# A change to a kernel

A Trainium2 kernel in raw Bass. Each change is traced through the code before it is run; then its result is given, and at the end why.

## The inputs

From the reference program:

~~~python
kernel_name = 'mk_flamingo_gated_d2_seqx_r4_20b055'
~~~

The reference program's inputs, by name, type and shape:

~~~text
x: float32 [8, 256, 512]
ctx_2048: float32 [8, 256, 512]
mask_SxS2_bc0: bool [256, 256]
mask_BxS2_bk0: bool [8, 256]
g_xattn: float32 [2]
g_ffn: float32 [2]
L0_xattn_Wq: float32 [512, 512]
L0_xattn_bq: float32 [512]
L0_xattn_Wk: float32 [128, 512]
L0_xattn_bk: float32 [128]
L0_xattn_Wv: float32 [128, 512]
L0_xattn_bv: float32 [128]
L0_xattn_Wo: float32 [512, 512]
L0_xattn_bo: float32 [512]
L0_ffn_w_fc: float32 [2048, 512]
L0_ffn_w_proj: float32 [512, 2048]
L1_xattn_Wq: float32 [512, 512]
L1_xattn_Wg: float32 [512, 512]
L1_xattn_bg: float32 [512]
L1_xattn_Wkv: float32 [1024, 512]
L1_xattn_Wo: float32 [512, 512]
L1_ffn_w12: float32 [8, 512, 512]
L1_ffn_w3: float32 [8, 512, 256]
L1_ffn_router_w: float32 [8, 512]
L1_ffn_expert_bias: float32 [8]
L1_ffn_sw1: float32 [2048, 512]
L1_ffn_sw2: float32 [2048, 512]
L1_ffn_sw3: float32 [512, 2048]
~~~

## The kernel

This version passes the check below. Parts that the changes do not touch are left out, as marked.

~~~python
from contextlib import ExitStack
import concourse.bass as bass
from concourse import mybir
F32 = mybir.dt.float32
F16 = mybir.dt.float16
U8 = mybir.dt.uint8
I32 = mybir.dt.int32
ALU = mybir.AluOpType
ACT = mybir.ActivationFunctionType
AX_X = mybir.AxisListType.X
P = 128
B, S, D = 8, 256, 512
# ... lines 13 to 15 left out
H0, G0, HD0 = 32, 8, 16
# ... lines 17 to 19 left out
FS, E, FR = 2048, 8, 256
TOP = 2
NT = (B * S * TOP - E) // P + E
CH = 256
# ... lines 24 to 34 left out
def flamingo(nc, a, out, phases="ABCD"):
    with ExitStack() as ctx:
        used = {}
        def sb(name, shape, dt=F32, stack=None):
            used[name] = used.get(name, 0) + 1
            name = name if used[name] == 1 else f"{name}_{used[name]}"
            return (stack or ctx).enter_context(nc.sbuf_tensor(name, shape, dt))
# ... lines 42 to 59 left out
        bank = [ctx.enter_context(nc.psum_tensor(f"bank{i}", [P, 512], F32)) for i in range(8)]
# ... lines 61 to 91 left out
        def three(out_ap, lhi, llo, rhi, rlo, first, last_one):
            nc.tensor.matmul(out_ap, lhi, rhi, start=first, stop=False)
# ... lines 94 to 105 left out
        l_ch, l_var, l_rstd, l_nm, l_half = (sem("l_" + n) for n in ("chain", "var", "rstd", "nmean", "half"))
# ... lines 107 to 127 left out
        def ln_moments(dve, kind, b):
# ... lines 129 to 137 left out
            nc.vector.tensor_scalar(n_ve[:, l % 2, :], n_mv[:, l % 2, :, 1], 1e-5, None, ALU.add).then_inc(l_var, 1)
# ... lines 139 to 142 left out
        def ln_mean(dve, kind, b):
            l = nth[(kind, b)]
            dve.wait_ge(l_rstd, l + 1)
            nc.vector.scalar_tensor_tensor(out=n_mean[:, l % 2, :], in0=n_mv[:, l % 2, :, 0], scalar=-1.0,
                                           in1=n_rstd[:, l % 2, :], op0=ALU.mult, op1=ALU.mult).then_inc(l_nm, 1)
# ... lines 148 to 228 left out
def phase_a(nc, a, env):
    sem, bank, bank16, X, ident, ident16, tg = (env[k] for k in (
        "sem", "bank", "bank16", "X", "ident", "ident16", "tg"))
# ... lines 232 to 235 left out
    def sb(name, shape, dt=F32):
        return env["sb"](name, shape, dt, stack=st)
    KV = G0 * HD0
    NEG, ONE = 3 * HD0, 3 * HD0 + 1
# ... lines 240 to 268 left out
    blow = sb("a_blow", [1, NB], F16)
    ones2 = sb("a_ones2", [2, P], F16)
    bias_of = {"q": slice(0, D), "kv": slice(D, D + 2 * KV), "o": slice(D + 2 * KV, NB)}
    madd = sb("a_madd", [P, 2, S], F16)
    maddT = sb("a_maddT", [P, 2, S], F16)
    pad = sb("a_pad", [P, 2, B, 2])
    qs = sb("a_qs", [P, 2, H0, STK], F16)
    qT = sb("a_qT", [P, 2, H0 // 2, S], F16)
    ks = sb("a_ks", [P, 2, G0, 3, STK], F16)
    kn, kp = ks[:, :, :, 0, :], ks[:, :, :, 1, :]
    kT = sb("a_kT", [P, 2, 2 * G0, S], F16)
    VW = 2 * HD0 + 1
    vv = sb("a_v", [P, 3, 2, G0, VW], F16)
    mx = sb("a_mx", [P, 2, 2, 2, H0 // 4])
    nmx = sb("a_nmx", [P, 2, 2, H0 // 2], F16)
    nT = sb("a_nT", [H0 // 2, 2, 2 * P], F16)
    NP = 4
# ... lines 286 to 298 stand in the diff
    x_in = [sem(f"n_x{i}") for i in range(3)]
    c_in = [sem(f"n_c{i}") for i in range(2)]
    w_in, o_in, g_tr, g_hi, g_lo = (sem("g_" + n) for n in ("in", "wo_in", "tr", "hi", "lo"))
    o_hi, o_lo, o_tp = (sem("o_" + n) for n in ("hi", "lo", "turned"))
    n_ch, n_var, n_rstd, n_nm, n_nrm, n_half = (sem("n_" + n) for n in (
        "chain", "var", "rstd", "nmean", "normed", "half"))
    c_hi, c_lo, c_wr, x_hi, x_lo = (sem("n_" + n) for n in ("chi", "clo", "cwritten", "xhi", "xlo"))
    c_tp = [sem(f"n_cturned{i}") for i in range(2)]
    x_tp = [sem(f"n_xturned{i}") for i in range(2)]
    s_in = [sem(f"t_in{i}") for i in range(NST)]
    t_use, t_mag, t_part, t_tot, t_red, t_ch = (sem("t_" + n) for n in (
        "use", "mag", "part", "tot", "red", "chain"))
    t_tp = [sem(f"t_turned{i}") for i in range(2)]
    NS = 2 * G0 * 2
    LAG = 3
    BST, BAV, BS, BM = 0, 2, 4, 6
    PQ, PK = (10, 14), (12, 16)
# ... lines 316 to 322 stand in the diff
    CUT_AT = [1, 6, 11, 17, 23, 28]
    LAST_AT = [1, 3, 5, 7, 9, 11, 13, 15, 17, 19, 21, 23, 25, 27]
    def which(m):
        u = m % 16
        return u // 8, 4 * (m // 16) + 2 * (u // 4 % 2) + u % 2, u // 2 % 2
    def summed(b, n):
        if b < 4 and n in SUM_AT:
            return 8 * b + SUM_AT.index(n)
    def cut_piece(b, n):
        if 4 <= b < 7 and n in CUT_AT:
            return 6 * (b - 4) + CUT_AT.index(n)
        if b == 7 and n in LAST_AT:
            return 18 + LAST_AT.index(n)
    def xt_count(f):
        return 64 * (f // 2 + f % 2)
    def ct_count(f):
        return 64 * (f // 2 + 1)
# ... lines 340 to 352 left out
    with nc.Block() as block:
        @block.sync
        def _(sp):
# ... lines 356 to 386 left out
            def place_maxima(b, h):
                sp.wait_ge(ev["nc"], 2 * b + h + 1)
                for half in range(2):
                    r = 4 * HD0 * half + NEG
                    sp.dma_start(qT[r:r + 1, b % 2, 8 * h:8 * h + 8, :], nT[8 * half:8 * half + 8, h, :])\
# ... lines 392 to 427 left out
            for b in range(B):
# ... lines 429 to 431 left out
                for n in range(NS):
# ... lines 433 to 452 left out
        def _(pe):
            pe.sem_inc(ev["AV"], 4)
            def wait(n, b, count=1, per=1):
                pe.wait_ge(ev[n], b * per + count)
# ... lines 457 to 464 left out
            def q_of(b, tt):
# ... lines 466 to 472 left out
                if tt == 0 and b >= 3:
                    wait("x0", b - 3)
                project(bank[BM][:, :], XTh, XTl, wqh, wql, b, tt, f"Q{tt}", "q")
            def kv_of(b, tt):
                if tt:
                    wait("lv0", b)
                else:
# ... lines 480 to 482 left out
                    if b >= 3:
                        wait("x1", b - 3)
# ... lines 485 to 508 left out
            def scores(b, par, m):
                tt, g, half = which(m)
                bk = bank[BS + m % 2]
                wait("M", b, m + 1, NS)
# ... lines 513 to 515 left out
                if half == 0:
                    nc.tensor.matmul(bk[:, :].rearrange("p (r k) -> p r k", r=2), ident16[:, :],
                                     madd[:, tt, :].unsqueeze(1).broadcast_to([P, 2, S]), start=True, stop=True)
                for r in range(2):
                    last = nc.tensor.matmul(bk[:, r * S:(r + 1) * S], qT[:, par, 2 * g + r, tt * P:(tt + 1) * P],
                                            kT[:, par, 2 * g + half, :], start=False, stop=True,
                                            skip_group_check=True)
                last.then_inc(ev["S"], 1)
            def turn_maxima(b, h):
                wait("nm", b, h + 1, 2)
                for tt in range(2):
                    last = nc.tensor.transpose(bank16(BM)[0:H0 // 2, tt * P:(tt + 1) * P], nmx[:, h, tt, :], ident16[:, :])
                last.then_inc(ev["nt"], 1)
            def turned_scores(b, par, n):
                g, half, kc = n // 4, n // 2 % 2, n % 2
                bk = bank[BST + n % 2]
                wait("E", b, n + 1, NS)
                if n % 16 == 0:
                    wait(f"ng{n // 16}", b, 32, 32)
                if half == 0:
                    nc.tensor.matmul(bk[:, :].rearrange("p (r k) -> p r k", r=2), ident16[:, :],
                                     maddT[:, kc, :].unsqueeze(1).broadcast_to([P, 2, S]), start=True, stop=True)
                nc.tensor.matmul(bk[:, :], kT[:, par, 2 * g + half, kc * P:(kc + 1) * P],
                                 qT[:, par, 2 * g:2 * g + 2, :].rearrange("p r q -> p (r q)"),
# ... lines 540 to 563 stand in the diff
                                                   ident[:, :])
                    last.then_inc(ev[f"To{tt}"], 1)
            def output(b, tt):
                if b == 0 and tt == 0:
                    pe.wait_ge(o_tp, 16 * 2 * KC)
                wait(f"lO{tt}", b)
                for k in range(KC):
                    env["three"](bank[BM + tt][:, :], oTh[:, tt, k, :], oTl[:, tt, k, :], woh[:, k, :], wol[:, k, :],
                                 k == 0, False)
                nc.tensor.matmul(bank[BM + tt][:, :], ones2[:, :], bias[:, bias_of["o"]], start=False,
                                 stop=True).then_inc(ev[f"O{tt}"], 1)
            for t in range(2):
                pe.wait_ge(n_nrm, t + 1)
                for k in range(KC):
                    last = nc.tensor.transpose(bank[t][:, k * P:(k + 1) * P], stage[:, t, k * P:(k + 1) * P], ident[:, :])
                last.then_inc(g_tr, 1)
            pe.wait_ge(w_in, 48)
# ... lines 581 to 610 left out
            for m in range(NS):
# ... lines 612 to 626 left out
            def body(b, par, more, more2):
# ... lines 628 to 632 left out
                for n in range(NS):
# ... lines 634 to 637 left out
                    if n >= LAG:
                        times_v(b, n - LAG)
                    elif b:
                        times_v(b - 1, NS + n - LAG)
# ... lines 642 to 655 left out
                    if b and n == OTURN:
# ... lines 657 to 659 left out
                        if b >= 2:
                            wait("x1", b - 2)
# ... lines 662 to 664 left out
                    if more and n == NEG0:
                        if more2:
                            wait("lq1", b + 2)
                        elif b:
                            wait("x0", b - 1)
# ... lines 670 to 682 left out
            for n in range(NS - LAG, NS):
# ... lines 684 to 688 left out
        def _(act):
            act.sem_inc(ev["E"], 2)
            def wait(n, b, count=1, per=1):
                act.wait_ge(ev[n], b * per + count)
            def high_q(b, tt):
# ... lines 694 to 696 left out
                nc.scalar.activation(qs[:, tt, :, 0:2 * HD0].rearrange("p h (r c) -> p h r c", r=2),
                                     bank[BM][:, :].rearrange("p (h c) -> p h c", h=H0).unsqueeze(2)
                                     .broadcast_to([P, H0, 2, HD0]), ACT.Copy, scale=HD0 ** -0.5)\
                  .then_inc(ev[f"hq{tt}"], 1)
            def high_kv(b, tt):
                wait(f"KV{tt}", b)
                if b:
                    wait("tk", b - 1, tt + 3, 4)
                k4 = bank[BM + 1][:, 0:KV].rearrange("p (g c) -> p g c", g=G0).unsqueeze(2).broadcast_to([P, G0, 2, HD0])
                p4, n4 = (t[:, tt, :, 0:3 * HD0].rearrange("p g (r c) -> p g r c", r=3)[:, :, 0:3:2, :] for t in (kp, kn))
                nc.scalar.activation(vv[:, b % 3, tt, :, 0:HD0], bank[BM + 1][:, KV:2 * KV].rearrange("p (g c) -> p g c", g=G0),
                                     ACT.Copy).then_inc(ev[f"hv{tt}"], 1)
                if b == 0:
                    act.wait_ge(k_ch, 2)
                nc.scalar.activation(ks[:, tt, :, 0:2, ONE], pad[:, tt, b:b + 1, :].broadcast_to([P, G0, 2]), ACT.Copy)
                nc.scalar.activation(p4, k4, ACT.Copy)
                nc.scalar.activation(n4, k4, ACT.Copy, scale=-1.0).then_inc(ev[f"hk{tt}"], 1)
            def take_maxima(b, h):
                wait("nt", b, h + 1, 2)
# ... lines 716 to 721 stand in the diff
                    nc.scalar.activation(oTh[:, tt], bank[BM + tt][:, :].rearrange("p (k c) -> p k c", k=KC), ACT.Copy)\
                      .then_inc(ev[f"hO{tt}"], 1)
            def normal(f, t):
                act.wait_ge(n_nm, f + 1)
                if f:
                    act.wait_ge(c_lo, 2 * f + 2)
                dst = fbuf[:, t, :] if f else stage[:, t, :]
                nc.scalar.activation(dst, X[:, 2 * f + t, :], ACT.Identity, bias=nmean[:, t:t + 1],
                                     scale=rstd[:, t:t + 1]).then_inc(n_nrm, 1)
            def absolute(i):
                act.wait_ge(s_in[i % NST], 16 * (i // NST) + 16)
                if i >= 2:
                    act.wait_ge(t_use, i - 1)
                nc.scalar.activation(tern[:, i % 2, :], stage[:, i % NST, :], ACT.Abs,
                                     accum_out=part[:, i:i + 1]).then_inc(t_use, 1)
            def sign(i):
                act.wait_ge(t_mag, i + 1)
# ... lines 739 to 745 left out
            nc.scalar.activation(bias[0:1, :], brow[:, :], ACT.Copy).then_inc(k_bhi, 1)
            normal(0, 0)
            normal(0, 1)
            for g in range(8):
# ... lines 750 to 755 left out
                    dst, src = wkvh[:, 2 * (g - 6):2 * (g - 6) + 2, :], bank[g][:, :].rearrange("p (k c) -> p k c", k=2)
                nc.scalar.activation(dst, src, ACT.Copy).then_inc(g_hi, 1)
            for tt in range(2):
                high_q(0, tt)
                high_kv(0, tt)
            normal(1, 0)
            normal(1, 1)
            for tt in range(2):
                high_q(1, tt)
                high_kv(1, tt)
            take_maxima(0, 0)
            normal(2, 0)
            normal(2, 1)
            take_maxima(0, 1)
            def body(b, par, more, more2):
                for n in range(NS):
                    wait("ST", b, n + 1, NS)
                    act.wait_ge(ev["AV"], b * NS + n + 1)
# ... lines 774 to 779 stand in the diff
                        sign(cut_piece(b, n))
                    if b and n == NEG1:
                        take_maxima(b, 1)
                    if b and n == OTURN:
                        high_output(b - 1)
                    if more and n == NEG0:
                        take_maxima(b + 1, 0)
                    if b + 3 < B and n in (11, 13):
                        normal(b + 3, (n - 11) // 2)
                    if not more2:
                        continue
                    for tt in range(2):
                        if n == PQ[tt] + 1:
                            high_q(b + 2, tt)
# ... lines 794 to 799 stand in the diff
            pool.sem_inc(ev["L"], 2)
            nc.gpsimd.memset(mhalf[:, :], -0.5).then_inc(n_half, 1)
            nc.gpsimd.memset(ones[:, :], 1.0).then_inc(n_half, 1)
            nc.gpsimd.memset(unround[:, :], -ROUND).then_inc(n_half, 1)
            pool.wait_ge(n_half, 3)
            def deviation(f):
                pool.wait_ge(n_var, f + 1)
                nc.gpsimd.tensor_tensor(rstd[:, :], ve[:, :], mhalf[:, :], ALU.pow).then_inc(n_rstd, 1)
            def ctx_high(f, t):
                pool.wait_ge(c_in[t], 16 * f + 16)
                if f >= 2:
                    pool.wait_ge(x_tp[(f - 1) % 2], xt_count(f - 1))
                elif f:
                    pool.wait_ge(c_tp[0], ct_count(0))
                    pool.wait_ge(c_wr, 64)
                nc.gpsimd.tensor_copy(fcut[:, t, 0, :], fbuf[:, t, :]).then_inc(c_hi, 1)
            def ctx_low(f, t):
# ... lines 817 to 851 left out
            FRONT = {2: (ctx_high, 0), 4: (ctx_low, 0), 7: (ctx_high, 1), 9: (ctx_low, 1),
                     14: (x_high, 0), 16: (x_low, 0), 19: (x_high, 1), 21: (x_low, 1)}
            def body(b, par, more, more2):
                for n in range(NS):
                    pool.wait_ge(ev["E"], b * NS + n + 3)
                    nc.gpsimd.tensor_tensor(pl[:, n % NP, :], prob[:, n % 2, :], ph[:, n % NP, :],
                                            ALU.subtract).then_inc(ev["L"], 1)
                    if b + 3 < B:
                        if n == 5:
                            deviation(b + 3)
                        if n in FRONT:
                            part_of, t = FRONT[n]
                            part_of(b + 3, t)
            bodies(body)
        @block.vector
        def _(dve):
            for n, credit in (("ON", 2), ("M", 2)):
# ... lines 869 to 875 stand in the diff
                if f < 3:
                    dve.wait_ge(x_in[f], 16)
                if f:
                    dve.wait_ge(n_nrm, 2 * f)
                for t in range(2):
                    last = nc.vector.bn_stats(stats[:, t, :], X[:, 2 * f + t, :])
                nlink(last)
                nc.vector.memset(hold[:, :], 0.0)
                for t in range(2):
                    last = nc.vector.bn_aggr(mv[:, t, :], stats[:, t, :])
                nlink(last)
                nc.vector.tensor_scalar(ve[:, :], mv[:, :, 1], 1e-5, None, ALU.add).then_inc(n_var, 1)
            def mean(f):
                dve.wait_ge(n_rstd, f + 1)
                nc.vector.scalar_tensor_tensor(out=nmean[:, :], in0=mv[:, :, 0], scalar=-1.0, in1=rstd[:, :],
                                               op0=ALU.mult, op1=ALU.mult).then_inc(n_nm, 1)
            def magnitude(i):
# ... lines 893 to 895 left out
                nc.vector.tensor_scalar(stage[:, l % NST, :], stage[:, l % NST, :], scale[:, 2 + m:3 + m], ROUND,
                                        ALU.mult, ALU.add).then_inc(t_mag, 1)
            def scales():
                dve.wait_ge(t_tot, 1)
                tlink(nc.vector.tensor_scalar(scale[:, 0:2], bank[BM + 1][:, 0:2], 1.0 / (F0 * D), None, ALU.mult))
                tlink(nc.vector.tensor_scalar(scale[:, 4:6], scale[:, 0:2], 1e-6, None, ALU.add))
                tlink(nc.vector.reciprocal(scale[:, 2:4], scale[:, 4:6]))
                nc.vector.tensor_tensor(scale[:, 6:7], scale[:, 1:2], tg[:, 2:3], ALU.mult).then_inc(t_red, 1)
            def low_q(b, tt):
                wait(f"hq{tt}", b)
                nc.vector.scalar_tensor_tensor(out=qs[:, tt, :, 2 * HD0:3 * HD0],
                                               in0=bank[BM][:, :].rearrange("p (h c) -> p h c", h=H0), scalar=HD0 ** -0.5,
                                               in1=qs[:, tt, :, 0:HD0], op0=ALU.mult, op1=ALU.subtract)\
                  .then_inc(ev[f"lq{tt}"], 1)
            def low_kv(b, tt):
                wait(f"hk{tt}", b)
                k3 = bank[BM + 1][:, 0:KV].rearrange("p (g c) -> p g c", g=G0)
                nc.vector.tensor_tensor(kn[:, tt, :, HD0:2 * HD0], kp[:, tt, :, 0:HD0], k3, ALU.subtract)
                nc.vector.tensor_tensor(kp[:, tt, :, HD0:2 * HD0], k3, kp[:, tt, :, 0:HD0],
                                        ALU.subtract).then_inc(ev[f"lk{tt}"], 1)
                wait(f"hv{tt}", b)
                nc.vector.tensor_tensor(vv[:, b % 3, tt, :, HD0 + 1:VW],
                                        bank[BM + 1][:, KV:2 * KV].rearrange("p (g c) -> p g c", g=G0),
                                        vv[:, b % 3, tt, :, 0:HD0], ALU.subtract).then_inc(ev[f"lv{tt}"], 1)
            def take(b, tt, h, what):
                dst, src, n, c = (qT, BM, "tq", "cq") if what == "q" else (kT, BM + 1, "tk", "ck")
                wait(n, b, 2 * h + tt + 1, 4)
                nc.vector.tensor_copy(dst[:, b % 2, 8 * h:8 * h + 8, tt * P:(tt + 1) * P],
                                      bank16(src).rearrange("p (j q) -> p j q", j=8)).then_inc(ev[c], 1)
            def maxima(b, m):
                tt, g, half = which(m)
                h = m // 16
                wait("S", b, m + 1, NS)
                nc.vector.tensor_reduce(mx[:, h, tt, half, 2 * (g % 4):2 * (g % 4) + 2],
                                        bank[BS + m % 2][:, :].rearrange("p (r k) -> p r k", r=2), AX_X, ALU.max)\
                  .then_inc(ev["M"], 1)
                if m % 16 == 15:
                    wait("M", b, m + 3, NS)
                    if b:
                        wait("nt", b - 1, h + 1, 2)
# ... lines 936 to 951 stand in the diff
                    wait(f"hO{tt}", b)
                    nc.vector.tensor_tensor(oTl[:, tt], bank[BM + tt][:, :].rearrange("p (k c) -> p k c", k=KC),
                                            oTh[:, tt], ALU.subtract).then_inc(ev[f"lO{tt}"], 1)
            def residual(b):
                for tt in range(2):
                    wait(f"O{tt}", b)
                    nc.vector.scalar_tensor_tensor(out=X[:, 2 * b + tt, :], in0=bank[BM + tt][:, :], scalar=tg[:, 0:1],
                                                   in1=X[:, 2 * b + tt, :], op0=ALU.mult, op1=ALU.add)\
                      .then_inc(ev[f"x{tt}"], 1)
            klink = Chain(dve, k_ch)
            nc.vector.memset(qs[:, :, :, :], 0.0)
            nc.vector.memset(ks[:, :, :, :, :], 0.0)
            klink(nc.vector.memset(mx[:, :, :, :, :], 0.0))
            nc.vector.memset(qs[:, :, :, ONE:ONE + 1], 1.0)
            nc.vector.memset(kp[:, :, :, NEG:NEG + 1], 1.0)
            nc.vector.memset(kn[:, :, :, NEG:NEG + 1], -1.0)
            nc.vector.memset(vv[:, :, :, :, HD0:HD0 + 1], 1.0)
# ... lines 969 to 985 left out
            nc.vector.tensor_scalar(padf[:, :], pad8[:, :], MASKED, None, ALU.mult).then_inc(k_pad, 1)
            nc.vector.tensor_scalar(madd[:, :, :], m8[:, :, :], MASKED, None, ALU.mult).then_inc(k_m, 1)
            dve.wait_ge(k_tr, 1)
            nc.vector.tensor_scalar(pad[:, :, :, 0], bank[0][:, 0:2 * B].rearrange("p (t b) -> p t b", t=2), -1.0, None,
                                    ALU.mult)
# ... lines 991 to 1002 left out
            for m in range(NS):
                if m == 4:
                    moments(2)
                if m == 8:
                    mean(2)
                if m in (4, 12):
                    low_q(1, m // 8)
                if m in (8, 16):
                    low_kv(1, m // 8 - 1)
                if m in (21, 25):
                    take(1, (m - 21) // 4, 0, "q")
                if m in (23, 27):
                    take(1, (m - 23) // 4, 0, "k")
                maxima(0, m)
            def body(b, par, more, more2):
                link = Chain(dve, ev["ch"], b * PER)
                if b == 4:
# ... lines 1020 to 1028 stand in the diff
                        residual(b - 1)
                    if b + 3 < B and n == 4:
                        moments(b + 3)
                    if b + 3 < B and n == 8:
                        mean(b + 3)
                    if cut_piece(b, n) is not None:
                        magnitude(cut_piece(b, n))
                    if more:
                        maxima(b + 1, n)
                        if TURN1 <= n < TURN1 + 4:
                            take(b + 1, (n - TURN1) // 2, 1, "qk"[(n - TURN1) % 2])
                    if not more2:
                        continue
                    for tt in range(2):
                        if n == PQ[tt] + 1:
                            low_q(b + 2, tt)
                        if n == PK[tt] + 1:
                            low_kv(b + 2, tt)
                    if TURN0 <= n < TURN0 + 4:
                        take(b + 2, (n - TURN0) // 2, 0, "qk"[(n - TURN0) % 2])
                old[0] = link
                if b == 3:
                    dve.wait_ge(t_use, NPIECE)
# ... lines 1052 to 1058 stand in the diff
def phase_b(nc, a, env):
    sem, bank, X, ident, tg = (env[k] for k in ("sem", "bank", "X", "ident", "tg"))
    wfc, wpj, scale, fx, fcut, cwh, cwl = (env[k] for k in ("wfc", "wpj", "scale", "fx", "fcut", "cwh", "cwl"))
    xch, xcl, CTh, CTl, c_ct, ctx_hi, ctx_lo = (env[k] for k in ("xch", "xcl", "CTh", "CTl", "c_ct", "ctx_hi", "ctx_lo"))
    st = ExitStack()
    def sb(name, shape, dt=F32):
        return env["sb"](name, shape, dt, stack=st)
    NH = F0 // D
    HC = F0 // P
    LEAD = 4
    XTh = sb("b_xTh", [P, KC, LEAD * P], F16)
    XTl = sb("b_xTl", [P, KC, LEAD * P], F16)
    fstats = sb("b_fstats", [P, LEAD, 6])
    fmv = sb("b_fmv", [P, LEAD, 2])
    fve = sb("b_fve", [P, LEAD, 2])
    frs = sb("b_frs", [P, LEAD, 2, 2])
    fq = sb("b_fq", [P, LEAD, 3])
# ... lines 1076 to 1095 left out
    b_mh, b_ch, f_var, f_rs, f_nm, f_xn, f_cl, f_hi, f_lo = (sem("bf_" + n) for n in (
        "half", "chain", "var", "rstd", "nmean", "normed", "clipped", "hi", "lo"))
# ... lines 1098 to 1104 left out
    with nc.Block() as block:
# ... lines 1106 to 1195 left out
        def _(act):
# ... lines 1197 to 1213 left out
            def high(n):
# ... lines 1215 to 1217 left out
                for g in range(NH):
                    cols = slice(g * D, (g + 1) * D)
                    nc.scalar.activation(hcut[:, n % 2, 0, cols], h32[:, n % 2, cols], ACT.Copy).then_inc(b_hi, 1)
            def high_weight(g):
                w, k = group(g)
                act.wait_ge(w_tr, g + 1)
                nc.scalar.activation(cwh[:, w, k, :], bank[6 + g % 2][:, :], ACT.Copy).then_inc(w_hi, 1)
# ... lines 1225 to 1317 left out
        def _(dve):
            link = Chain(dve, b_ch)
            def front_moments(f, v):
# ... lines 1321 to 1326 left out
                nc.vector.tensor_scalar(fve[:, s, v:v + 1], fmv[:, s, 1:2], (1e-5, 1e-6)[v], None,
                                        ALU.add).then_inc(f_var, 1)
            def front_mean(f, v):
                s = f % LEAD
                dve.wait_ge(f_rs, 2 * f + v + 1) if f >= LEAD else dve.wait_ge(f_rs, LEAD * v + f + 1)
                nc.vector.scalar_tensor_tensor(out=frs[:, s, v, 1:2], in0=fmv[:, s, 0:1], scalar=-1.0,
                                               in1=frs[:, s, v, 0:1], op0=ALU.mult, op1=ALU.mult).then_inc(f_nm, 1)
            def clip(x, q):
                link(nc.vector.tensor_reduce(q[:, 0:1], x, AX_X, ALU.max, apply_absolute_value=True))
                nc.vector.tensor_scalar(q[:, 1:2], q[:, 0:1], WITHIN, None, ALU.mult)
                link(nc.vector.tensor_scalar(q[:, 2:3], q[:, 0:1], -WITHIN, None, ALU.mult))
# ... lines 1338 to 1347 left out
            def moments(n):
                nc.vector.memset(hold[:, :], 0.0)
                link(nc.vector.bn_aggr(mv[:, n % 2, :], stats[:, n % 2, :, :].rearrange("p h s -> p (h s)")))
                nc.vector.tensor_scalar(ve[:, n % 2:n % 2 + 1], mv[:, n % 2, 1:2], 1e-6, None, ALU.add).then_inc(b_var, 1)
            def mean(n):
                dve.wait_ge(b_rs, n + 1)
                nc.vector.scalar_tensor_tensor(out=rs[:, n % 2, 1:2], in0=mv[:, n % 2, 0:1], scalar=-1.0,
                                               in1=rs[:, n % 2, 0:1], op0=ALU.mult, op1=ALU.mult).then_inc(b_nm, 1)
# ... lines 1356 to 1358 left out
            def result(n):
                dve.wait_ge(b_dn, n + 1)
                nc.vector.scalar_tensor_tensor(out=X[:, n, :], in0=bank[ACC + n % 2][:, :], scalar=scale[:, 6:7],
                                               in1=X[:, n, :], op0=ALU.mult, op1=ALU.add).then_inc(b_out, 1)
# ... lines 1363 to 1420 left out
def phase_c(nc, a, env):
    sem, bank, X, ident, tg = (env[k] for k in ("sem", "bank", "X", "ident", "tg"))
# ... lines 1423 to 1426 left out
    def sb(name, shape, dt=F32):
        return env["sb"](name, shape, dt, stack=st)
    WQ, WG, WK, WV, WO = range(5)
    GPH = P // HD1
    VW, AW = P + 1, P + GPH
# ... lines 1432 to 1436 left out
    vv = sb("c_v", [P, 2, KC, VW])
# ... lines 1438 to 1446 left out
    names = ("K0", "K1", "V0", "V1", "Q0", "Q1", "G0", "G1",
             "eK0", "eK1", "eQ0", "eQ1", "tG0", "tG1", "cV0", "cV1", "lG0", "lG1",
             "pK0", "pK1", "pQ0", "pQ1",
             "SUM", "mSUM", "ATT0", "ATT1", "fATT0", "fATT1", "OG0", "OG1", "hO", "lO", "tO0", "tO1", "O0", "O1",
             "X0", "X1", "ch")
    ev = {n: sem("c_" + n) for n in names}
# ... lines 1453 to 1459 left out
    with nc.Block() as block:
        @block.sync
        def _(sp):
            sp.dma_start(bg[:, :], env["row"](a["L1_xattn_bg"])).then_inc(c_in, 16)
            def turn_output(b):
                if b:
                    sp.wait_ge(ev["O1"], b)
# ... lines 1467 to 1507 left out
        def _(pool):
            nc.gpsimd.memset(vv[:, :, :, P:VW], 1.0).then_inc(c_one, 1)
# ... lines 1510 to 1530 left out
        def _(pe):
            pe.wait_ge(c_one, 1)
            def wait(n, b):
                pe.wait_ge(ev[n], b + 1)
# ... lines 1535 to 1550 left out
            for b in range(B):
# ... lines 1552 to 1564 left out
                for c in range(KC):
                    dst = bank[0][:, c * VW:(c + 1) * VW] if c < 3 else bank[1][:, 0:VW]
                    for tt in range(2):
                        last = nc.tensor.matmul(dst, kk[:, tt, c * P:(c + 1) * P], vv[:, tt, c, :], start=(tt == 0),
# ... lines 1569 to 1572 left out
                for half in range(2):
                    if b:
                        wait(f"X{half}", b - 1)
                    for oc in range(2):
                        o = (2 * half + oc) * P
                        for k in range(KC):
                            last = env["three"](bank[4 + half][:, oc * 2 * P:(oc + 1) * 2 * P],
                                                wh[:, WQ, k, o:o + P], wl[:, WQ, k, o:o + P],
                                                XTh[:, k, b % 2, :], XTl[:, k, b % 2, :], k == 0, k == KC - 1)
                    last.then_inc(ev[f"Q{half}"], 1)
# ... lines 1583 to 1595 left out
        def _(act):
            def step(n, b, dst, src, then, func=ACT.Copy, scale=1.0):
# ... lines 1598 to 1600 left out
            def high_output(b):
                for tt in range(2):
# ... lines 1603 to 1605 left out
                    nc.scalar.activation(ogc[:, tt, 0, :], og[:, tt, :], ACT.Copy).then_inc(ev["hO"], 1)
            for b in range(B):
# ... lines 1608 to 1613 left out
                step("V", b, lambda tt: vv[:, tt, :, 0:P], lambda tt: bank[2 + tt][:, :].rearrange("p (k c) -> p k c", k=KC),
# ... lines 1615 to 1625 left out
        def _(dve):
            link = Chain(dve, ev["ch"])
            def wait(n, b):
                dve.wait_ge(ev[n], b + 1)
            def phi(dst, e, src, n):
                link(nc.vector.tensor_scalar(e, e, 1.0, None, ALU.min))
                nc.vector.scalar_tensor_tensor(out=dst, in0=src, scalar=0.0, in1=e, op0=ALU.max,
                                               op1=ALU.add).then_inc(ev[n], 1)
            def result(b):
                for tt in range(2):
                    wait(f"O{tt}", b)
                    xt = X[:, 2 * b + tt, :]
                    nc.vector.scalar_tensor_tensor(out=xt, in0=bank[4 + tt][:, :], scalar=tg[:, 1:2], in1=xt,
                                                   op0=ALU.mult, op1=ALU.add).then_inc(ev[f"X{tt}"], 1)
            def keep_blocks():
                for c0, n, src in ((0, 3, bank[0][:, 0:3 * VW]), (3, 1, bank[1][:, 0:VW])):
                    s3 = src.rearrange("p (c w) -> p c w", c=n)
                    nc.vector.tensor_tensor(kv[:, c0:c0 + n, 0:P], s3[:, :, 0:P],
                                            blocks[:, :].unsqueeze(1).broadcast_to([P, n, P]), ALU.mult)
                    last = nc.vector.tensor_tensor(kv[:, c0:c0 + n, P:AW], s3[:, :, P:VW].broadcast_to([P, n, GPH]),
                                                   heads[:, :].unsqueeze(1).broadcast_to([P, n, GPH]), ALU.mult)
                last.then_inc(ev["mSUM"], 1)
            def attend(b, tt):
# ... lines 1649 to 1653 left out
                nc.vector.tensor_scalar(den[:, tt, 0:3 * GPH].rearrange("p (c h) -> p c h", c=3), a3[:, :, P:AW], 1e-6,
                                        None, ALU.add)
                link(nc.vector.tensor_scalar(den[:, tt, 3 * GPH:H1], a1[:, P:AW], 1e-6, None, ALU.add))
                link(nc.vector.reciprocal(den[:, tt, :], den[:, tt, :]))
                for c in range(3):
                    nc.vector.tensor_tensor(
                        og[:, tt, c * P:(c + 1) * P].rearrange("p (h c) -> p h c", h=GPH),
                        a3[:, c, 0:P].rearrange("p (h c) -> p h c", h=GPH),
                        den[:, tt, c * GPH:(c + 1) * GPH].unsqueeze(2).broadcast_to([P, GPH, HD1]), ALU.mult)
                wait(f"tG{tt}", b)
                nc.vector.tensor_scalar(gt[:, tt, :], gt[:, tt, :], 0.5, 0.5, ALU.mult, ALU.add)
                last = nc.vector.tensor_tensor(
                    og[:, tt, 3 * P:D].rearrange("p (h c) -> p h c", h=GPH),
                    a1[:, 0:P].rearrange("p (h c) -> p h c", h=GPH),
                    den[:, tt, 3 * GPH:H1].unsqueeze(2).broadcast_to([P, GPH, HD1]), ALU.mult)
                last.then_inc(ev[f"fATT{tt}"], 1)
                wait(f"fATT{tt}", b)
                nc.vector.tensor_tensor(og[:, tt, :], og[:, tt, :], gt[:, tt, :], ALU.mult).then_inc(ev[f"OG{tt}"], 1)
            link(nc.vector.reduce_sum(heads[:, :], ident[:, :].rearrange("p (h c) -> p h c", h=GPH), AX_X))
            link(nc.vector.tensor_copy(blocks[:, :].rearrange("p (h c) -> p h c", h=GPH),
                                       heads[:, :].unsqueeze(2).broadcast_to([P, GPH, HD1])))
            dve.wait_ge(c_in, 16)
            for b in range(B):
# ... lines 1677 to 1692 left out
                for tt in range(2):
                    wait(f"G{tt}", b)
                    nc.vector.tensor_tensor(gt[:, tt, :], bank[6 + tt][:, :], bg[:, :], ALU.add).then_inc(ev[f"lG{tt}"], 1)
# ... lines 1696 to 1701 left out
def phase_d(nc, a, env):
    sem, bank, X, ident, tg, three = (env[k] for k in ("sem", "bank", "X", "ident", "tg", "three"))
    XTh, XTl, whs, wls, whd, wld, rows = (env[k] for k in ("XTh", "XTl", "whs", "wls", "whd", "wld", "rows"))
    st = ExitStack()
    def sb(name, shape, dt=F32, stack=None):
        return env["sb"](name, shape, dt, stack=stack or st)
    HC = FR // P
    JC = CH // P
    NS = FS // CH
# ... lines 1711 to 1713 left out
    LAST = NS - 1
# ... lines 1715 to 1752 left out
    before = sb("r_before", [P, TILES, E], F32, rst)
# ... lines 1754 to 1779 left out
    r_in, r_wt, r_whi, r_wlo, r_lg, r_lt, r_turn, r_add, r_sig, r_ch, r_cst, r_one, r_msk, r_cnt, r_cut, r_hot, r_used, \
        r_who, r_done = (sem("r_" + n) for n in (
            "in", "wt", "whi", "wlo", "lg", "ltaken", "turned", "add", "sig", "ch", "const", "ones", "chosen",
# ... lines 1783 to 1808 left out
    for c in range(2, NS):
# ... lines 1810 to 1853 left out
    def act_step(act, s):
# ... lines 1855 to 1861 left out
        nc.scalar.activation(hh[:, s % 2, :], hid[:, s % 2, :], ACT.Copy).then_inc(d_hi, 1)
    def dve_hid(dve, s):
        dve.wait_ge(d_u, s + 1)
        dve.wait_ge(d_s, s + 1)
        nc.vector.tensor_tensor(hid[:, s % 2, :], hid[:, s % 2, :], bank[UP][:, :], ALU.mult).then_inc(d_hm, 1)
# ... lines 1867 to 1869 left out
    def dve_result(dve, n):
        dve.wait_ge(d_dn, (n + 1) * JC)
        for tt in range(TPB):
            xt = X[:, n % BPC * TPB + tt, :]
            last = nc.vector.scalar_tensor_tensor(out=xt, in0=bank[tt][:, :], scalar=tg[:, 3:4], in1=xt,
                                                  op0=ALU.mult, op1=ALU.add)
# ... lines 1876 to 1883 left out
    with nc.Block() as block:
# ... lines 1885 to 1961 left out
        def _(pe):
# ... lines 1963 to 2033 left out
            for s in range(NS * SPC):
# ... lines 2035 to 2065 left out
            pe_down(pe, NS * SPC - 1)
        @block.scalar
        def _(act):
            act.wait_ge(r_wt, 1)
            nc.scalar.activation(rwT[:, :, 0:E], bank[TR][:, 0:KC * E].rearrange("p (k e) -> p k e", k=KC),
                                 ACT.Copy).then_inc(r_whi, 1)
# ... lines 2072 to 2077 left out
            def routed_high(j):
# ... lines 2079 to 2081 left out
                nc.scalar.activation(hh[:, j % 2, 0:FR], bank[ETH + j % 2][:, 0:FR], ACT.Copy).then_inc(e_hi, 1)
            def routed_result(j):
# ... lines 2084 to 2086 left out
                nc.scalar.activation(y[:, j % YR, :], bank[EDN + j % 2][:, :], ACT.Copy).then_inc(e_y, 1)
            for s in range(NS * SPC):
# ... lines 2089 to 2097 left out
                if s < SPC and s % JC == JC - 1:
# ... lines 2099 to 2102 left out
                    nc.scalar.activation(lgT[:, t % 2, :], bank[LG][0:2 * E, :], ACT.Copy).then_inc(r_lt, 1)
# ... lines 2104 to 2107 left out
        def _(dve):
# ... lines 2109 to 2111 left out
            def add_logits():
# ... lines 2113 to 2115 left out
                nc.vector.tensor_tensor(rank[:, :, :], lg[:, :, 0:E], cmp_[:, :, :], ALU.add).then_inc(r_add, 1)
            def take_scores():
                dve.wait_ge(r_sig, 1)
                link(nc.vector.tensor_tensor(sel[:, :, :], sc[:, :, :],
                                             ebias[:, :].unsqueeze(1).broadcast_to([P, TILES, E]), ALU.add))
                link(nc.vector.memset(rank[:, :, :], 0.0))
            def compare(d):
                link(nc.vector.tensor_tensor(cmp_[:, :, 0:E - d], sel[:, :, 0:E - d], sel[:, :, d:E], ALU.is_ge))
                link(nc.vector.tensor_tensor(rank[:, :, d:E], rank[:, :, d:E], cmp_[:, :, 0:E - d], ALU.add))
                link(nc.vector.tensor_tensor(cmp_[:, :, 0:E - d], sel[:, :, d:E], sel[:, :, 0:E - d], ALU.is_gt))
                link(nc.vector.tensor_tensor(rank[:, :, 0:E - d], rank[:, :, 0:E - d], cmp_[:, :, 0:E - d], ALU.add))
            def choose():
                nc.vector.tensor_scalar(chosen[:, :, :], rank[:, :, :], TOP - 0.5, None, ALU.is_lt).then_inc(r_msk, 1)
                link(nc.vector.scalar_tensor_tensor(out=sel[:, :, :], in0=rank[:, :, :], scalar=TOP - 0.5,
                                                    in1=sc[:, :, :], op0=ALU.is_lt, op1=ALU.mult))
                link(nc.vector.reduce_sum(tot[:, :], sel[:, :, :], AX_X))
                link(nc.vector.tensor_scalar(tot[:, :], tot[:, :], 1e-9, None, ALU.add))
                link(nc.vector.reciprocal(inv[:, :], tot[:, :]))
                link(nc.vector.tensor_tensor(sel[:, :, :], sel[:, :, :],
                                             inv[:, :].unsqueeze(2).broadcast_to([P, TILES, E]), ALU.mult))
                link(nc.vector.tensor_scalar(sel[:, :, :], sel[:, :, :], tg[:, 3:4], None, ALU.mult))
                link(nc.vector.memset(before[:, 0, :], 0.0))
            here = bank[TR][:, TILES * E:2 * TILES * E].rearrange("p (t e) -> p t e", t=TILES)
            def prefix(t0, t1):
                dve.wait_ge(r_cnt, 1)
                for t in range(t0, t1):
                    link(nc.vector.tensor_tensor(before[:, t, :], before[:, t - 1, :], here[:, t - 1, :], ALU.add))
            def lay_out():
                link(nc.vector.tensor_tensor(count[:, :], before[:, TILES - 1, :], here[:, TILES - 1, :], ALU.add))
                link(nc.vector.tensor_scalar(count[:, :], count[:, :], 1.0 / P, None, ALU.mult))
                link(nc.vector.tensor_tensor(over[:, :, :], count[:, :].unsqueeze(2).broadcast_to([P, E, TILES]),
                                             stepf[:, 0:TILES].unsqueeze(1).broadcast_to([P, E, TILES]), ALU.is_gt))
                link(nc.vector.reduce_sum(tiles[:, :], over[:, :, :], AX_X))
                link(nc.vector.memset(start[:, 0:1], 0.0))
                for e in range(E):
                    link(nc.vector.tensor_tensor(start[:, e + 1:e + 2], start[:, e:e + 1], tiles[:, e:e + 1], ALU.add))
            def places():
                link(nc.vector.tensor_scalar(count[:, :], start[:, 0:E], float(P), None, ALU.mult))
                link(nc.vector.tensor_tensor(place[:, :, :], before[:, :, :],
                                             bank[TR][:, 0:TILES * E].rearrange("p (t e) -> p t e", t=TILES), ALU.add))
                link(nc.vector.tensor_tensor(place[:, :, :], place[:, :, :],
                                             count[:, :].unsqueeze(1).broadcast_to([P, TILES, E]), ALU.add))
            def slots(c):
                link(nc.vector.tensor_scalar(mask[:, :, :], rank[:, :, :], float(c), None, ALU.is_equal))
                link(nc.vector.tensor_tensor(cmp_[:, :, :], mask[:, :, :], place[:, :, :], ALU.mult))
                link(nc.vector.reduce_sum(slotf[:, c, :], cmp_[:, :, :], AX_X))
                link(nc.vector.tensor_tensor(cmp_[:, :, :], mask[:, :, :], sel[:, :, :], ALU.mult))
                link(nc.vector.reduce_sum(share[:, c, :], cmp_[:, :, :], AX_X))
            def owners():
                link(nc.vector.tensor_copy(slot[:, :, :], slotf[:, :, :]))
                link(nc.vector.tensor_tensor(past[:, :, :], stepf[0:1, 0:NT].unsqueeze(2).broadcast_to([1, NT, E]),
                                             start[0:1, 1:E + 1].unsqueeze(1).broadcast_to([1, NT, E]), ALU.is_ge))
# ... lines 2168 to 2170 left out
            def whereabouts():
                link(nc.vector.tensor_scalar(tile_of[:, :, :], slotf[:, :, :], 1.0 / P, 0.5 / P - 0.5, ALU.mult, ALU.add))
                link(nc.vector.tensor_scalar(tile_of[:, :, :], tile_of[:, :, :], ROUND, None, ALU.add))
                link(nc.vector.tensor_scalar(tile_of[:, :, :], tile_of[:, :, :], ROUND, None, ALU.subtract))
                link(nc.vector.scalar_tensor_tensor(out=row_of[:, :, :], in0=tile_of[:, :, :], scalar=-float(P),
                                                    in1=slotf[:, :, :], op0=ALU.mult, op1=ALU.add))
            def one_hot(n):
# ... lines 2178 to 2181 left out
                nc.vector.tensor_scalar(at_tile[:, n % NO, :], stepf[:, 0:NT], tile_of[:, c, t:t + 1], tokenf[:, t:t + 1],
                                        ALU.is_equal, ALU.mult).then_inc(r_hot, 1)
# ... lines 2184 to 2186 left out
            def combine(n):
# ... lines 2188 to 2191 left out
                nc.vector.scalar_tensor_tensor(out=X[:, t, :], in0=back[:, n % NB, :],
                                               scalar=share[:, n % TOP, t:t + 1],
                                               in1=X[:, t, :], op0=ALU.mult, op1=ALU.add).then_inc(c_x, 1)
            def finish(n):
                dve.wait_ge(d_dn, (n + 1) * JC)
                dve.wait_ge(c_x, TOP * TPB * (n % BPC + 1))
                for tt in range(TPB):
                    xt = X[:, n % BPC * TPB + tt, :]
                    nc.vector.scalar_tensor_tensor(out=xt, in0=bank[tt][:, :], scalar=tg[:, 3:4], in1=xt,
                                                   op0=ALU.mult, op1=ALU.add).then_inc(c_done, 1)
                dve.sem_inc(d_acc, 1)
            def routed_mul(j):
                dve.wait_ge(e_s, j + 1)
                nc.vector.tensor_tensor(hid[:, j % 2, 0:FR], hid[:, j % 2, 0:FR], bank[EUP + j % 2][:, FR:2 * FR],
                                        ALU.mult).then_inc(e_m, 1)
# ... lines 2207 to 2220 left out
            for s in range(NS * SPC):
# ... lines 2222 to 2268 left out
            finish(NS * BPC - 1)
# ... lines 2270 to 2290 left out
~~~

## The check

Each version is built for the chip and then run in the instruction-level simulator with its race detector on. The run must end, and the outputs must be finite and agree with the reference within bounds. A version can fail by a data race, a semaphore race, a deadlock, NaN or inf, wrong values, a read of memory that it has not written, or a refusal by the build. The simulator fills memory that was never written with NaN and refuses most reads of bytes that still belong to an earlier tile.

## Change 1, to the kernel above

~~~diff
--- before.py
+++ after.py
@@ -286,13 +286,15 @@
     prob = sb("a_prob", [P, 2, D])
     ph = sb("a_ph", [P, NP, D], F16)
     pl = sb("a_pl", [P, NP, D], F16)
-    rec = sb("a_rec", [P, 2, 2, 8])
+    rec = sb("a_rec", [P, 2, 2, 4])
+    oa = sb("a_oa", [P, 2, 2, 4, HD0])
+    ob = sb("a_ob", [P, 2, 2, 4, HD0])
     on = sb("a_on", [P, 2, 2, D])
     oTh = sb("a_oTh", [P, 2, KC, P], F16)
     oTl = sb("a_oTl", [P, 2, KC, P], F16)
     names = ("Q0", "Q1", "KV0", "KV1", "hq0", "hq1", "lq0", "lq1", "hk0", "hk1",
              "lk0", "lk1", "hv0", "hv1", "lv0", "lv1", "tq", "tk", "cq", "ck", "S", "M", "nm",
-             "nt", "nc", "ng0", "ng1", "ST", "E", "L", "AV", "ON", "To0", "To1", "hO0", "hO1", "lO0", "lO1", "O0", "O1", "x0", "x1", "ch")
+             "nt", "nc", "ng0", "ng1", "ST", "E", "L", "AV", "ON", "oc", "To0", "To1", "hO0", "hO1", "lO0", "lO1", "O0", "O1", "x0", "x1", "ch")
     ev = {n: sem("a_" + n) for n in names}
     k_in, k_ch, k_pad, k_tr, k_m = (sem("k_" + n) for n in ("in", "chain", "pad", "tr", "mask"))
     k_bin, k_bhi, k_blo, k_bias = (sem("k_" + n) for n in ("bias_in", "bias_hi", "bias_lo", "bias"))
@@ -316,7 +318,7 @@
     TURN0, TURN1 = 19, 0
     NEG0, NEG1 = 18, 4
     OTURN, OUT = 5, (7, 8)
-    NORM = LAG + 8
+    NORM = LAG + 5
     NPIECE = 32
     ROUND = 12582912.0
     SUM_AT = [1, 5, 9, 13, 17, 21, 25, 29]
@@ -540,24 +542,22 @@
                                  start=False, stop=True, skip_group_check=True).then_inc(ev["ST"], 1)
             def times_v(b, n):
                 g, half, kc = n // 4, n // 2 % 2, n % 2
-                if n % 8 == 0:
-                    wait("ON", b, g // 2 + 1, G0 // 2)
+                if n % 4 == 0:
+                    wait("ON", b, g + 1, G0)
                 wait("L", b, n + 3, NS)
-                into = bank[BAV + g // 2 % 2]
+                into = bank[BAV + g % 2]
                 for r in range(2):
                     for qt in range(2):
-                        c = (((qt * 2 + g % 2) * 2 + r) * 2 + half) * (HD0 + 1)
+                        c = ((qt * 2 + r) * 2 + half) * VW
                         q = slice((2 * r + qt) * P, (2 * r + qt + 1) * P)
-                        first = n % 8 == 0 and r == 0 and qt == 0
-                        nc.tensor.matmul(into[:, c:c + HD0 + 1], ph[:, n % NP, q], vv[:, b % 3, kc, g, 0:HD0 + 1],
+                        first = n % 4 == 0 and r == 0 and qt == 0
+                        nc.tensor.matmul(into[:, c:c + VW], ph[:, n % NP, q], vv[:, b % 3, kc, g, :],
                                          start=first, stop=False, skip_group_check=True)
-                        nc.tensor.matmul(into[:, c:c + HD0], ph[:, n % NP, q], vv[:, b % 3, kc, g, HD0 + 1:VW],
-                                         start=False, stop=False, skip_group_check=True)
                         last = nc.tensor.matmul(into[:, c:c + HD0 + 1], pl[:, n % NP, q], vv[:, b % 3, kc, g, 0:HD0 + 1],
                                                 start=False, stop=(kc == 1), skip_group_check=True)
                 last.then_inc(ev["AV"], 1)
             def turn_output(b):
-                wait("ON", b, G0 // 2 + 2, G0 // 2)
+                wait("ON", b, G0 + 2, G0)
                 for tt in range(2):
                     for k in range(KC):
                         last = nc.tensor.transpose(bank[BM + tt][:, k * P:(k + 1) * P], on[:, b % 2, tt, k * P:(k + 1) * P],
@@ -716,6 +716,13 @@
                 if b:
                     act.wait_ge(ev[f"ng{h}"], 32 * b)
                 nc.scalar.activation(nT[:, h, :], bank16(BM)[0:H0 // 2, 0:2 * P], ACT.Copy).then_inc(ev["nc"], 1)
+            def low_values(b, g):
+                wait("AV", b, 4 * g + 4 + NP, NS)
+                if G0 * b + g >= 2:
+                    act.wait_ge(ev["ON"], G0 * b + g + 1)
+                nc.scalar.activation(oa[:, g % 2], bank[BAV + g % 2][:, 0:8 * VW]
+                                     .rearrange("p (t h c) -> p t h c", t=2, h=4)[:, :, :, HD0 + 1:VW], ACT.Copy)\
+                  .then_inc(ev["oc"], 1)
             def high_output(b):
                 for tt in range(2):
                     wait(f"To{tt}", b)
@@ -774,6 +781,9 @@
                     wait("L", b, n + 1, NS)
                     nc.scalar.activation(ph[:, n % NP, :], bank[BST + n % 2][:, :], ACT.Exp)
                     nc.scalar.activation(prob[:, n % 2, :], bank[BST + n % 2][:, :], ACT.Exp).then_inc(ev["E"], 1)
+                    if n % 4 == (NORM - 1) % 4 and (b or n >= NORM - 1):
+                        g = G0 * b + (n + 1 - NORM) // 4
+                        low_values(g // G0, g % G0)
                     if summed(b, n) is not None:
                         absolute(summed(b, n))
                     if cut_piece(b, n) is not None:
@@ -794,6 +804,7 @@
                         if n == PK[tt] + 1:
                             high_kv(b + 2, tt)
             bodies(body)
+            low_values(B - 1, G0 - 1)
             high_output(B - 1)
         @block.gpsimd
         def _(pool):
@@ -869,7 +880,7 @@
                 dve.sem_inc(ev[n], credit)
             def wait(n, b, count=1, per=1):
                 dve.wait_ge(ev[n], b * per + count)
-            PER = G0 // 2
+            PER = G0
             nlink = Chain(dve, n_ch)
             tlink = Chain(dve, t_ch)
             def moments(f):
@@ -936,16 +947,17 @@
                     nc.vector.tensor_scalar(nmx[:, h, :, :].rearrange("p t e -> p (t e)"),
                                             mx[:, h].rearrange("p t e j -> p (t e j)"), -1.0, None, ALU.mult)\
                       .then_inc(ev["nm"], 1)
-            def normalise(link, b, p):
-                wait("AV", b, 8 * p + 8 + NP, NS)
-                wait("ON", b, p + 1, G0 // 2)
-                o = bank[BAV + p % 2][:, 0:16 * (HD0 + 1)].rearrange("p (t h c) -> p t h c", t=2, h=8)
-                link(nc.vector.reciprocal(rec[:, p % 2], o[:, :, :, HD0]))
-                if b >= 2 and p == 0:
+            def normalise(link, b, g):
+                wait("oc", b, g + 1, G0)
+                wait("ON", b, g + 1, G0)
+                o = bank[BAV + g % 2][:, 0:8 * VW].rearrange("p (t h c) -> p t h c", t=2, h=4)
+                nc.vector.reciprocal(rec[:, g % 2], o[:, :, :, HD0])
+                link(nc.vector.tensor_tensor(ob[:, g % 2], o[:, :, :, 0:HD0], oa[:, g % 2], ALU.add))
+                if b >= 2 and g == 0:
                     wait("To1", b - 2)
-                nc.vector.tensor_tensor(on[:, b % 2, :, p * P:(p + 1) * P].rearrange("p t (h c) -> p t h c", h=8),
-                                        o[:, :, :, 0:HD0],
-                                        rec[:, p % 2].unsqueeze(3).broadcast_to([P, 2, 8, HD0]), ALU.mult)\
+                nc.vector.tensor_tensor(on[:, b % 2, :, 4 * HD0 * g:4 * HD0 * (g + 1)]
+                                        .rearrange("p t (h c) -> p t h c", h=4), ob[:, g % 2],
+                                        rec[:, g % 2].unsqueeze(3).broadcast_to([P, 2, 4, HD0]), ALU.mult)\
                   .then_inc(ev["ON"], 1)
             def low_output(b):
                 for tt in range(2):
@@ -1020,9 +1032,9 @@
                     scales()
                 for n in range(NS):
                     if b and n == 3:
-                        normalise(old[0], b - 1, G0 // 2 - 1)
-                    if n >= NORM and (n - NORM) % 8 == 0:
-                        normalise(link, b, (n - NORM) // 8)
+                        normalise(old[0], b - 1, G0 - 1)
+                    if n >= NORM and (n - NORM) % 4 == 0:
+                        normalise(link, b, (n - NORM) // 4)
                     if b and n == OTURN + 1:
                         low_output(b - 1)
                     if b and n == OUT[1] + 1:
@@ -1052,7 +1064,7 @@
                     nc.vector.reduce_sum(sums[:, :], part[:, :].rearrange("p (m u) -> p m u", m=2), AX_X).then_inc(t_part, 1)
             old = [None]
             bodies(body)
-            normalise(old[0], B - 1, G0 // 2 - 1)
+            normalise(old[0], B - 1, G0 - 1)
             low_output(B - 1)
             residual(B - 1)
     st.close()
~~~

### Trace

1. The diff, hunk by hunk.
 - `rec` shrinks to [P,2,2,4]; new SBUF tiles `oa` and `ob` are [P,2,2,4,16] F32; new semaphore `oc`.
 - `NORM` goes from `LAG + 8` (11) to `LAG + 5` (8).
 - `times_v`: groups of four n instead of eight, bank BAV + g % 2, regions of VW = 33 columns, and the separate low-value matmul is merged into a wide one. `turn_output` waits ON with per = G0.
 - ACT: new `low_values(b, g)` copies columns 17..32 of each region to `oa`, increments `oc`; called in the n loop and once after `bodies`.
 - DVE: `PER = G0`; `normalise` works per g from `oc`, using `rec`, `ob` and `on`.
 - DVE loop: `normalise(old[0], b - 1, G0 - 1)` at n == 3, otherwise every 4 n from NORM; final call with G0 - 1.

2. Shapes. 8 regions × 33 = 264 fp32 columns, or 1056 bytes, inside one 2 KiB bank. `c = ((qt*2 + r)*2 + half)*VW` agrees with the view `(t h c)`, t=2, h=4, c=33. The last region starts at 7*33 = 231 and ends at 264. The destination `4*HD0*g` = 64g, plus 16h with h = 2r + half, equals the former p*128 + (g%2)*64 + 16h. The layout holds.

3. Accumulation bits. At n=0 of a group, r=0, qt=0, `start=first` clears the bank's bits and writes columns 0..32. The next region's wide matmul finds clear bits and overwrites, then the `pl` matmul over 17 columns adds where bits are set. Do the half=1 regions, first reached at n=2, come out right? Their columns have had clear bits since the group's start, so they overwrite. The Trainium skill's PSUM page allows exactly this: first_mm only on the first matmul, disjoint columns afterwards. The three products ph·vhi, ph·vlo and pl·vhi remain, the second now in columns 17..32 and added by `ob`. Closed.

4. Operands. ACT reads PSUM fp32 and writes SBUF. DVE's add reads one PSUM tensor and one SBUF tensor, the multiply reads SBUF. Each instruction has at most one PSUM tensor input. `oa` and `ob` add 1024 bytes each per partition, while `rec` loses 64; growth is small.

5. ACT waits, with AV starting at 4. `low_values(b,g)` waits AV >= 32b + 4g + 8, which is times_v(4g+3) complete. At b=0, n=7: g=0, AV >= 8; the same iteration already waited AV >= n+1 = 8. At b=1, n=3: G = 8 + (-1) = 7, so (0,7), AV >= 36, equal to the loop's 32+3+1. No new block there. Calls per body: n=7,11,...,31 give g=0..6, and n=3 gives g=7 of the previous batch. All eight are covered, with (7,7) after the loop.

6. Does ACT overwrite `oa[G%2]` while DVE reads it? It waits ON >= G+1. With credit 2 and complete normalisation, that value means normalise(G-2) is done. ACT and DVE reads of the same bank are ordered by `oc`, since DVE waits oc >= G+1 before its reciprocal.

7. DVE loop trips, where NORM = 3 + 5 = 8. The condition `n >= NORM and (n - NORM) % 4 == 0` with n < 32 holds for n = 8, 12, 16, 20, 24, 28. These give `(n - NORM) // 4` = 0, 1, 2, 3, 4, 5. g=6 would need n=32, outside `range(NS)`. The call at n == 3 of the next body handles `G0 - 1` = 7. Is g=6 handled elsewhere? The printed hunk runs from the head of the n loop through the normalise calls, and the remainder of body up to `old[0] = link` and the tail are printed too; only g=7 appears. The old code had p=0,1,2 at n=11,19,27 and p=3 at n=3, all four. So now each batch gets seven normalisations instead of eight.

8. ON values for b=0. Credit 2 plus g=0..5 gives 8 at the end of body 0. PE times_v at n=28 (g=7) waits ON >= 8: met. ACT low_values(0,6) waits 7 and low_values(0,7) waits 8: both met. In body 1 at n=3 DVE runs normalise(0,7): oc >= 8 is met by ACT, ON >= 8 met, and ON becomes 9. times_v(1,0) waits ON >= 9: met. Until here nothing blocks, and the group 6 bank is reused only after ACT's read, ordered through oc and ON.

9. `turn_output(0)` now does `wait("ON", b, G0 + 2, G0)`: ON >= 10. ON stands at 9. The next increment is normalise(1,0), at DVE body 1, n=8. Can DVE reach n=8? At n = OTURN + 1 = 6 it runs `low_output(0)`, which waits `hO0` >= 1. `hO0` comes from ACT's `high_output(0)`, which waits `To0` >= 1. `To0` is incremented only in `turn_output(0)`, behind the ON >= 10 wait. The cycle is PE waiting ON, DVE waiting hO0, ACT waiting To0. The exact PE call line is left out, but the cycle holds wherever PE calls it, because the wait is inside `turn_output` and DVE's low_output precedes its n=8 normalise.

10. The chain count disagrees as well: `PER = G0` places body 1's link base at 8, while body 0 makes only 7 link calls. Chain's body is left out, so this is only a second sign of the same omission. Missing `on` columns 384..447 would also be unwritten, but the transposes that would read them lie behind the blocked wait.

11. Weighing. The wide matmul, the `oa` handoff and the bank reuse close. The missing g=6 normalisation is certain on every schedule and leaves ON one short at the first output turn, before any unwritten column can be read. The forecast is that PE, ACT and DVE stop for ever in body 1.

Verdict before the run: it deadlocks (chance of passing: 3 in 100).

### Result

The version deadlocked.

~~~text
DeadlockException: Deadlock detected!
simulate(): machine quiescent with 48 timeline(s) still parked — deadlock:
  core 0 I-1670: parked on SemWait { wait: SyncWait { sync_type: semaphore, id: 148, ant_name: Some("a_ON"), wait_mode: sem_ge_imm, wait_value: Some(10), wait_reg: None }, receive_overhead_ns: 29 }
  core 0 I-1690: parked on DeviceAcqu
~~~

## Trying a fix

Steps 7 to 9 found it: the printed park on a_ON with wait_value 10 is `turn_output(0)`, stuck at 9 because group 6 is never normalised. The other parked timelines are cut off. NORM must be at most 7; `LAG + 4` moves both engines' calls.

~~~diff
--- before.py
+++ after.py
@@ -319,5 +319,5 @@
     NEG0, NEG1 = 18, 4
     OTURN, OUT = 5, (7, 8)
-    NORM = LAG + 5
+    NORM = LAG + 4
     NPIECE = 32
     ROUND = 12582912.0
~~~

With NORM 7, DVE normalises groups 0 to 6 at n = 7 to 31 and group 7 at 3, so ON gains eight and PER fits. ACT copies at n = 6 to 30 and 2, each after its exponentials. Its AV wait is now one above the loop's, so it needs PE's `times_v(b, n - 3)` in the same iteration. A cycle through left-out PE lines, or a later fault so far hidden, is the remaining risk, and looks small. Chance of passing: 84 in 100.

The patched version passed the check.

The pass confirms that all eight groups are normalised and that ACT's copies, now one n earlier, cause no block here; it was not run on a chip. The patch cures the fault and keeps the regrouping. "NORM must be at most 7" is too strong: a call for group 6 at the next body's head would also supply it. Wait value 10 also fits `times_v(1, 4)`; that the park "is `turn_output(0)`" rests on a left-out call line.

## Why change 1 failed

The rule comes from the code. With one group carried to n == 3 of the next body, the last of the others starts at NORM plus the period times the number of groups less two, and that must be below NS. The old kernel had 11 + 8 · 2 = 27. The change has 8 + 4 · 6 = 32, one past the last n. The waits and increments count this way on a chip too, so it would hang there.

The trace in hindsight. The forecast was right. Step 7 decided it by listing the trips; steps 8 and 9 turned the absent group into a total one short of the wait. Step 9 left the PE call line open, and the message names the instruction only as I-1670, not by its line. Step 10's chain mismatch (7 links against a base of 8) rests on `Chain`, whose body is left out, and no run shows it separately; the patched version makes 8 link calls per batch, so it lacks this mismatch and the unwritten columns 384..447. The pass also agrees with steps 3, 4 and 6 on the wide matmul and the `oa` handoff in the simulator. Step 5's equal AV counts hold for the failing version; in the patched one ACT's copy waits for one more than the loop does.

To carry over. When a pipelined loop is regrouped into smaller units with a new start offset, list every trip index and the carried-over call, and check that each unit is issued exactly once before comparing the semaphore totals with the later waits.
